# A change to a kernel

A Trainium2 kernel in raw Bass. Each change is traced through the code before it is run; then its result is given, and at the end why.

## The inputs

The reference program's inputs, by name, type and shape:

~~~text
x: float32 [50000, 128]
src: int32 [50000]
dst: int32 [50000]
L0_gnn_coeffs_t: float32 [3]
L0_gnn_lin_weight: float32 [3, 128, 128]
L0_gnn_lin_bias: float32 [3, 128]
L0_gnn_att_src: float32 [3, 1, 4, 32]
L0_gnn_att_dst: float32 [3, 1, 4, 32]
L1_gnn_W1: float32 [256, 128]
L1_gnn_b1: float32 [128]
L1_gnn_W2: float32 [128, 1]
L1_gnn_b2: float32 [1]
L1_gnn_Wl: float32 [128, 128]
L1_gnn_bl: float32 [128]
~~~

## The kernel

This version passes the check below. Parts that the changes do not touch are left out, as marked.

~~~python
import concourse.bass as bass
from concourse import mybir
from contextlib import ExitStack
F32 = mybir.dt.float32
I32 = mybir.dt.int32
ALU = mybir.AluOpType
ACT = mybir.ActivationFunctionType
AX = mybir.AxisListType
P = 128
N = 50000
E = 50000
D = 128
# ... lines 13 to 18 left out
EC = 14
T = 2 * EC * -(-E // (P * 2 * EC))
ECHUNKS = T // EC
SLOTS = EC + 1
# ... lines 23 to 26 left out
NC = 10
# ... lines 28 to 31 left out
NGROUP = 3
NGROUPS = -(-NC // NGROUP)
assert ECHUNKS % 2 == 0 and NGROUPS == 4
assert 0 < T - NCHUNKS * NC <= NGROUP
assert ((NCHUNKS - 2) // NB * NB + 2 + NB) * NC <= T + 2 * EC
# ... lines 37 to 39 left out
AGG = D + 2
RADIX = max(P, T)
def wait_past(eng, sem, value):
    if isinstance(value, int) and value <= 0:
        return
    eng.wait_ge(sem, value)
# ... lines 46 to 83 left out
class Mem:
    def __init__(self, nc, ctx):
        self.nc, self.ctx = nc, ctx
    def sb(self, name, shape, dt=F32):
        return self.ctx.enter_context(self.nc.sbuf_tensor(name, shape, dt))
    def ps(self, name, banks=1):
        return self.ctx.enter_context(self.nc.psum_tensor(name, [P, 512 * banks], F32))
# ... lines 91 to 94 left out
class Const:
    def __init__(self, m):
        self.ident = m.sb("ident", [P, P])
        self.ones = m.sb("ones", [P, P])
        self.before = m.sb("before", [P, P])
# ... lines 100 to 103 left out
        self.w1_dst = m.sb("w1_dst", [P, D])
        self.b1 = m.sb("b1", [P, D])
        self.w2 = m.sb("w2", [P, D])
        self.b2 = m.sb("b2", [P, 1])
# ... lines 108 to 126 left out
def constants(nc, m, k, coeffs, lin_weight, lin_bias, att_src, att_dst, w1, b1, w2, b2, wl, bl):
# ... lines 128 to 134 left out
    ps_w = m.ps("ps_w")
    ps_b = m.ps("ps_b")
# ... lines 137 to 139 left out
    with nc.Block() as block:
        @block.sync
        def _(sp):
            loads = [
# ... lines 144 to 147 left out
                (mix[:, :], coeffs.unsqueeze(0).to_broadcast([P, SLICES])),
                (k.w1_src[:, :], w1[0:D, :]),
                (k.w1_dst[:, :], w1[D:2 * D, :]),
                (k.b1[:, :], b1.unsqueeze(0).to_broadcast([P, D])),
                (k.w2[:, :], w2.rearrange("d one -> one d").to_broadcast([P, D])),
                (k.b2[:, :], b2.unsqueeze(0).to_broadcast([P, 1])),
                (k.wl[:, :], wl[:, :]),
                (k.bl[:, :], bl.unsqueeze(0).to_broadcast([P, D])),
# ... lines 156 to 162 left out
        def _(pool):
            wait_apart(pool, k.pool_past, filled, 1)
            nc.gpsimd.affine_select(out=k.ident[:, :], in_=k.ones[:, :], pattern=[[-1, P]], compare_op=ALU.is_equal,
# ... lines 166 to 174 left out
        def _(v):
# ... lines 176 to 194 left out
            v.tensor_copy(eye_att[:, 0:D], k.ident[:, :])
# ... lines 196 to 205 left out
def edges_in(nc, m, k, e, src, dst, flag):
# ... lines 207 to 210 left out
    ps_f = m.ps("ps_fall")
    blank, loaded, step, counted = m.sem("edges_blank"), m.sem("edges_loaded"), m.sem("falls_step"), m.sem("falls_counted")
    with nc.Block() as block:
        @block.sync
        def _(sp):
            wait_apart(sp, k.sp_past, blank, 1)
            loads = [
                (e.src[0:P - 1, 0:T], src[0:LAST_FULL].rearrange("(p t) -> p t", t=T)),
                (e.src[P - 1:P, 0:REST], src[LAST_FULL:E].unsqueeze(0)),
                (e.dst[0:P - 1, :], dst[0:LAST_FULL].rearrange("(p t) -> p t", t=T)),
                (e.dst[P - 1:P, 0:REST], dst[LAST_FULL:E].unsqueeze(0)),
                (prev[0:1, 1:T], dst[0:T - 1].unsqueeze(0)),
                (prev[1:P - 1, :], dst[T - 1:LAST_FULL - 1].rearrange("(p t) -> p t", t=T)),
                (prev[P - 1:P, 0:REST + 1], dst[LAST_FULL - 1:E].unsqueeze(0)),
# ... lines 225 to 247 left out
def edges_sorted(nc, m, k, e, flag, by_low, by_dst):
# ... lines 249 to 260 left out
    ps_c = m.ps("ps_count")
    ps_e = m.ps("ps_before")
# ... lines 263 to 344 left out
def k_ones(k, n):
    return k.ones[:, 0:1].to_broadcast([P, n])
# ... lines 347 to 390 left out
        ins = v.bn_stats(stats[0:parts, j, :], x(j))
# ... lines 392 to 403 left out
def nodes_in(nc, m, k, e, x, by_src, by_dst, pairs):
# ... lines 405 to 409 left out
    turned = [m.sb(f"turned{i}", [P, NGROUP, P]) for i in range(2)]
# ... lines 411 to 414 left out
    ps_t = [m.ps(f"ps_t{i}") for i in range(2)]
    ps_a = [m.ps(f"ps_a{i}") for i in range(2)]
    ps_b = [m.ps(f"ps_b{i}") for i in range(2)]
    ps_e = m.ps("ps_e")
    ps_s = m.ps("ps_s")
# ... lines 420 to 424 left out
    norm_done, turn_done, turn_kept, mul_done, mul_kept = (
# ... lines 426 to 436 left out
    with nc.Block() as block:
# ... lines 438 to 467 left out
        def _(v):
# ... lines 469 to 509 left out
            def keep(ch, g):
# ... lines 511 to 513 left out
                v.tensor_tensor(src_rows[ch.buf][0:p, j:j + n, :], ps_a[b][0:p, 0:n * XT].rearrange("p (j f) -> p j f", j=n),
                                k.proj_bias[0:p, 0:XT].unsqueeze(1).to_broadcast([p, n, XT]), op=ALU.add)
                v.tensor_tensor(pair_rows[ch.buf][0:p, j:j + n, D:PAIR],
                                ps_b[b][0:p, 0:n * D].rearrange("p (j f) -> p j f", j=n),
                                k.b1[0:p, :].unsqueeze(1).to_broadcast([p, n, D]), op=ALU.add).then_inc(mul_kept, 1)
            def keep_scores(ch):
# ... lines 520 to 522 left out
                v.tensor_tensor(e_scores[:, 0:cols, :], ps_s[:, 0:cols * HEADS].rearrange("p (j f) -> p j f", j=cols),
                                small[ch.buf][:, 6, NC:NC + cols].unsqueeze(2).to_broadcast([P, cols, HEADS]),
                                op=ALU.mult).then_inc(e_read, 1)
                v.wait_ge(e_read, ch.c + 1)
                v.tensor_tensor(dst_rows[ch.buf][:, 0:cols, D:XD], e_scores[:, 0:cols, :],
                                k.proj_bias[:, XT:XT + HEADS].unsqueeze(1).to_broadcast([P, cols, HEADS]),
                                op=ALU.add).then_inc(e_kept, 1)
            def body(now, _1, soon):
                if soon:
                    statistics(soon)
                for g in range(NGROUPS):
                    if now and g < now.groups():
                        keep(now, g)
# ... lines 536 to 543 left out
        def _(act):
            def turn(ch, g):
# ... lines 546 to 549 left out
                act.activation(turned[b][:, 0:n, 0:p], ps_t[b][:, 0:n * D].rearrange("p (j f) -> p j f", j=n)[:, :, 0:p],
                               ACT.Copy).then_inc(turn_kept, 1)
# ... lines 552 to 556 left out
            def norm(ch, g):
                p, s = ch.parts, small[ch.buf]
                q, b, j0, n = ch.group(g)
                for j in range(j0, j0 + n):
                    act.activation(src_rows[ch.buf][0:p, j, 0:D], pair_rows[ch.buf][0:p, j, 0:D], ACT.Relu,
                                   bias=s[0:p, 7, j:j + 1], scale=s[0:p, 6, j:j + 1])
                j0, n = edge_group(ch, g)
                for j in range(j0, j0 + n):
                    ins = act.activation(centred[ch.buf][:, j, :], dst_rows[ch.buf][:, j, 0:D], ACT.Relu,
                                         bias=s[:, 8, NC + j:NC + j + 1])
                ins.then_inc(norm_done, 1)
            def body(now, next_, soon):
# ... lines 569 to 571 left out
                for g in range(NGROUPS):
# ... lines 573 to 576 left out
                    if soon and g == 1:
                        act.wait_ge(varied, soon.c + 1)
                        for p, t in sections(soon):
                            ins = act.activation(small[soon.buf][0:p, 5, t], small[soon.buf][0:p, 4, t], ACT.Sqrt,
                                                 bias=k.eps[0:p, :])
# ... lines 582 to 584 left out
        def _(pe):
            def turn_over(ch, g):
# ... lines 587 to 589 left out
                wait_past(pe, turn_kept, q - 1)
                for i in range(n):
                    ins = pe.transpose(ps_t[b][:, i * D:i * D + p], src_rows[ch.buf][0:p, j + i, 0:D], k.ident[0:p, 0:p])
# ... lines 593 to 595 left out
                for i in range(n):
                    ins = pe.transpose(ps_e[:, i * D:(i + 1) * D], centred[ch.buf][:, j + i, :], k.ident[:, :])
                ins.then_inc(e_turn_done, 1)
            def multiply(ch, g):
                p = ch.parts
                q, b, j, n = ch.group(g)
                pe.wait_ge(turn_kept, q + 1)
                wait_past(pe, mul_kept, q - 1)
                for i in range(n):
                    pe.matmul(ps_a[b][0:p, i * XT:(i + 1) * XT], turned[b][:, i, 0:p], k.proj[:, 0:XT], start=True, stop=True)
                    ins = pe.matmul(ps_b[b][0:p, i * D:(i + 1) * D], turned[b][:, i, 0:p], k.w1_src[:, :], start=True, stop=True)
# ... lines 607 to 626 left out
def attention(nc, m, k, e, by_src, by_dst, pairs, h_rev, sums, joint):
    HALF = EC // 2
# ... lines 629 to 635 left out
    score_in = m.sb("score_in", [P, HEADS, SLOTS])
    reset_in = m.sb("reset_in", [P, HEADS, SLOTS])
    peak = m.sb("peak", [P, HEADS, SLOTS])
    gap = m.sb("gap", [P, 2, HEADS, EC])
    fade = m.sb("fade", [P, HEADS, SLOTS])
    weight = m.sb("weight", [P, HEADS, SLOTS])
    total = m.sb("total", [P, HEADS, SLOTS])
    over = m.sb("over", [P, HEADS, EC])
    fades = m.sb("fades", [P, D, SLOTS])
    part = m.sb("part", [P, D, SLOTS])
    acc = m.sb("acc", [P, D, SLOTS])
# ... lines 647 to 653 left out
    turned = [m.sb(f"at_turned{i}", [P, HALF, P]) for i in range(2)]
    zeros = m.sb("zeros", [P, EC * AGG])
    ps_t = [m.ps(f"at_ps_t{i}", 2) for i in range(2)]
    ps_p = [m.ps(f"at_ps_p{i}", 2) for i in range(2)]
# ... lines 658 to 661 left out
    zeroed, ready, set_up = m.sem("at_zeroed"), m.sem("at_indices"), m.sem("at_set_up")
# ... lines 663 to 665 left out
    norm_done, turn_done, turn_kept, mul_done, rows_done, scanned = (
# ... lines 667 to 671 left out
    with nc.Block() as block:
# ... lines 673 to 698 left out
        def _(sp):
            wait_apart(sp, k.sp_past, set_up, 1)
# ... lines 701 to 718 left out
        def _(v):
# ... lines 720 to 729 left out
            v.memset(zeros[:, :], 0.0).then_inc(set_up, 1)
            v.wait_ge(set_up, 1)
            def chunk(c, b, turn):
# ... lines 733 to 739 left out
                v.tensor_copy(score_in[:, :, 0:1], peak[:, :, EC:SLOTS])
                v.tensor_copy(weight[:, :, 0:1], total[:, :, EC:SLOTS])
                v.tensor_copy(part[:, :, 0:1], acc[:, :, EC:SLOTS])
                v.tensor_copy(reset_in[:, :, 1:SLOTS], e.reset[:, cols].unsqueeze(1).to_broadcast([P, HEADS, EC])).then_inc(step, 1)
# ... lines 744 to 748 left out
                v.scalar_tensor_tensor(out=score_in[:, :, 1:SLOTS], in0=score[:, :, :], scalar=SLOPE, in1=score[:, :, :],
# ... lines 750 to 755 left out
                v.tensor_tensor(score[:, :, :], peak[:, :, 0:EC], reset_in[:, :, 1:SLOTS], op=ALU.add).then_inc(step, 1)
                v.tensor_tensor(gap[:, 1, :, :], score_in[:, :, 1:SLOTS], peak[:, :, 1:SLOTS], op=ALU.subtract)
                at(4)
                v.tensor_tensor(gap[:, 0, :, :], score[:, :, :], peak[:, :, 1:SLOTS], op=ALU.subtract).then_inc(gaps, 1)
# ... lines 760 to 763 left out
                v.tensor_tensor(part[:, :, 1:SLOTS].rearrange("p (h f) j -> p h f j", h=HEADS),
                                xs[:, :, 0:D].rearrange("p j (h f) -> p h f j", h=HEADS),
                                weight[:, :, 1:SLOTS].unsqueeze(2).to_broadcast([P, HEADS, CH, EC]),
                                op=ALU.mult).then_inc(step, 1)
                v.wait_ge(scanned, 3 * c + 2)
                v.tensor_scalar(over[:, :, :], total[:, :, 1:SLOTS], 1e-16, None, op0=ALU.add).then_inc(step, 1)
# ... lines 770 to 776 left out
                v.tensor_tensor(mixed[:, :, :].rearrange("p j (h f) -> p h f j", h=HEADS),
                                acc[:, :, 1:SLOTS].rearrange("p (h f) j -> p h f j", h=HEADS),
                                score[:, :, :].unsqueeze(2).to_broadcast([P, HEADS, CH, EC]),
# ... lines 780 to 800 left out
                v.tensor_tensor(caught[:, :, :], acc[:, :, 1:SLOTS], mark.unsqueeze(1).to_broadcast([P, D, EC]), op=ALU.mult)
                v.tensor_tensor(few[:, 0, :, :], peak[:, :, 1:SLOTS], mark.unsqueeze(1).to_broadcast([P, HEADS, EC]), op=ALU.mult)
                v.tensor_tensor(few[:, 1, :, :], total[:, :, 1:SLOTS], mark.unsqueeze(1).to_broadcast([P, HEADS, EC]),
# ... lines 804 to 812 left out
                for half in range(2):
                    js = slice(half * HALF, half * HALF + HALF)
                    v.wait_ge(mul_done, 2 * c + half + 1)
                    v.tensor_tensor(out[:, js, D:PAIR], ps_p[half][:, 0:HALF * D].rearrange("p (j f) -> p j f", j=HALF),
                                    k.b1[:, :].unsqueeze(1).to_broadcast([P, HALF, D]), op=ALU.add).then_inc(rows_done, 1)
# ... lines 818 to 820 left out
            v.tensor_copy(joint["tail"][:, D + HEADS:D + 2 * HEADS], total[:, :, EC]).then_inc(set_up, 1)
            v.wait_ge(set_up, 2)
        @block.scalar
        def _(act):
            def chunk(c, b, turn):
                act.wait_ge(gaps, c + 1)
                act.activation(fade[:, :, 1:SLOTS], gap[:, 0, :, :], ACT.Exp).then_inc(fade_done, 1)
                act.activation(weight[:, :, 1:SLOTS], gap[:, 1, :, :], ACT.Exp).then_inc(weight_done, 1)
                act.wait_ge(fade_done, c + 1)
                act.activation(fades[:, :, :].rearrange("p (h f) j -> p h f j", h=HEADS),
                               fade[:, :, :].unsqueeze(2).to_broadcast([P, HEADS, CH, SLOTS]), ACT.Copy).then_inc(spread, 1)
                act.wait_ge(varied, c + 1)
                act.activation(small[:, 5, :], small[:, 4, :], ACT.Sqrt, bias=k.eps[:, :]).then_inc(rooted, 1)
# ... lines 834 to 837 left out
                for half in range(2):
                    for j in range(half * HALF, (half + 1) * HALF):
                        ins = act.activation(h_rows[b][:, EC - 1 - j, :], out_rows[b][:, j, 0:D], ACT.Relu,
                                             bias=small[:, 7, j:j + 1], scale=small[:, 6, j:j + 1])
                    ins.then_inc(norm_done, 1)
                for half in range(2):
                    act.wait_ge(turn_done, 2 * c + half + 1)
                    wait_past(act, mul_done, 2 * c + half - 1)
                    act.activation(turned[half][:, :, :], ps_t[half][:, 0:HALF * P].rearrange("p (j f) -> p j f", j=HALF),
                                   ACT.Copy).then_inc(turn_kept, 1)
            edge_chunks(act, chunk)
        @block.tensor
        def _(pe):
            def chunk(c, b, turn):
                for half in range(2):
                    pe.wait_ge(norm_done, 2 * c + half + 1)
                    wait_past(pe, turn_kept, 2 * c + half - 1)
                    for i in range(HALF):
                        ins = pe.transpose(ps_t[half][:, i * P:(i + 1) * P], h_rows[b][:, EC - 1 - (half * HALF + i), :], k.ident[:, :])
                    ins.then_inc(turn_done, 1)
                for half in range(2):
                    pe.wait_ge(turn_kept, 2 * c + half + 1)
                    wait_past(pe, rows_done, 2 * c + half - 1)
                    for i in range(HALF):
                        ins = pe.matmul(ps_p[half][:, i * D:(i + 1) * D], turned[half][:, i, :], k.w1_src[:, :], start=True, stop=True)
                    ins.then_inc(mul_done, 1)
            edge_chunks(pe, chunk)
def joints(nc, m, k, e, x, pairs, h_rev, joint):
# ... lines 866 to 869 left out
    same = [m.sb(f"j_same{i}", [P, 2, P]) for i in range(2)]
# ... lines 871 to 887 left out
    ps_k = m.ps("j_ps_k")
    ps_m = m.ps("j_ps_m", 2)
    ps_s = m.ps("j_ps_s", 1)
    ps_h = m.ps("j_ps_h")
    step, turned, peaks, weighed, gathered, out, stage, muls, acts = (
# ... lines 893 to 895 left out
    keyed, indexed, masked, summed, normed_, h_kept, ready = (
# ... lines 897 to 899 left out
    with nc.Block() as block:
        @block.vector
        def _(v):
# ... lines 903 to 918 left out
            v.wait_ge(turned, 1)
            keys = ps_k[:, 0:2 * P].rearrange("p (a f) -> p a f", a=2)
            for i in range(2):
                link(v.tensor_scalar(same[i][:, :, :], keys, key[:, i:i + 1], None, op0=ALU.is_equal))
            v.sem_inc(masked, 1)
            for i in range(2):
                link(v.tensor_scalar(pen[:, :, :], same[i][:, :, :], -1.0, BIG, op0=ALU.add, op1=ALU.mult))
                v.wait_ge(peaks, 1)
                link(v.tensor_tensor(cand[:, :, :], ps_m[:, :].rearrange("p (h a) -> p h a", h=HEADS),
                                     pen[:, :, :].rearrange("p a f -> p (a f)").unsqueeze(1).to_broadcast([P, HEADS, 2 * P]), op=ALU.add))
# ... lines 929 to 932 left out
            for i in range(2):
                v.tensor_tensor(scaled[:, i, 0:D].rearrange("p (h f) -> p h f", h=HEADS),
                                part[i][:, 0:D].rearrange("p (h f) -> p h f", h=HEADS),
                                fac[:, i, :].unsqueeze(2).to_broadcast([P, HEADS, CH]), op=ALU.mult)
                link(v.tensor_tensor(scaled[:, i, D:W], part[i][:, D + HEADS:D + 2 * HEADS], fac[:, i, :], op=ALU.mult))
            v.sem_inc(stage, 1)
            v.tensor_tensor(scrap[:, :], same[0][:, 0, :], k.upto[:, :], op=ALU.mult)
            link(v.tensor_reduce(cnt[:, 1:2], same[1][:, 0, :], AX.X, ALU.max))
# ... lines 941 to 955 left out
            for i in range(2):
# ... lines 957 to 959 left out
                link(v.tensor_tensor(rows[i][:, 0:D].rearrange("p (h f) -> p h f", h=HEADS),
                                     got[:, 0:D].rearrange("p (h f) -> p h f", h=HEADS),
                                     fac[:, i, :].unsqueeze(2).to_broadcast([P, HEADS, CH]), op=ALU.mult))
                link(v.tensor_tensor(rows[i][:, 0:D], rows[i][:, 0:D], xrow[i][:, 0:D], op=ALU.add))
            norm_stats(v, lambda j: rows[j][:, 0:D], stats, P, range(2)).then_inc(normed_, 1)
            norm_moments(v, stats, small, normed_, 0, P, 2)
            link(v.scalar_tensor_tensor(out=small[:, 4, :], in0=small[:, 3, :], scalar=0.25, in1=small[:, 2, :],
                                        op0=ALU.mult, op1=ALU.add))
            v.sem_inc(stage, 1)
            v.wait_ge(acts, 1)
            link(v.reciprocal(small[:, 6, :], small[:, 5, :]))
            link(v.scalar_tensor_tensor(out=small[:, 7, :], in0=small[:, 0, :], scalar=-0.5, in1=small[:, 6, :],
                                        op0=ALU.mult, op1=ALU.mult))
            v.sem_inc(stage, 1)
            v.wait_ge(muls, 2)
            for i in range(2):
                link(v.tensor_copy(hT[i][:, :], ps_h[:, i * P:(i + 1) * P]))
            v.sem_inc(stage, 1)
            v.wait_ge(muls, 4)
            for i in range(2):
                link(v.tensor_tensor(rows[i][:, D:PAIR], ps_h[:, 256 + i * D:256 + (i + 1) * D], k.b1[:, :], op=ALU.add))
            v.sem_inc(ready, 1)
        @block.scalar
        def _(act):
            act.wait_ge(stage, 1)
            act.activation(fac[:, :, :], fac[:, :, :], ACT.Exp).then_inc(weighed, 1)
            act.wait_ge(stage, 3)
            act.activation(small[:, 5, :], small[:, 4, :], ACT.Sqrt, bias=k.eps[:, :]).then_inc(acts, 1)
            act.wait_ge(stage, 4)
            for i in range(2):
                act.activation(h[i][:, :], rows[i][:, 0:D], ACT.Relu, bias=small[:, 7, i:i + 1],
                               scale=small[:, 6, i:i + 1]).then_inc(h_kept, 1)
        @block.tensor
        def _(pe):
            pe.wait_ge(keyed, 1)
            for i in range(2):
                ins = pe.transpose(ps_k[:, i * P:(i + 1) * P], key[:, i:i + 1].to_broadcast([P, P]), k.ident[:, :])
            ins.then_inc(turned, 1)
            for hd in range(HEADS):
                for i in range(2):
                    ins = pe.transpose(ps_m[:, (2 * hd + i) * P:(2 * hd + i + 1) * P],
                                       part[i][:, D + hd:D + hd + 1].to_broadcast([P, P]), k.ident[:, :])
            ins.then_inc(peaks, 1)
            pe.wait_ge(masked, 1)
            pe.wait_ge(stage, 2)
            for i in range(2):
                for j in range(2):
                    ins = pe.matmul(ps_s[:, i * W:(i + 1) * W], same[j][:, i, :], scaled[:, j, :], start=(j == 0), stop=(j == 1))
            ins.then_inc(summed, 1)
            for i in range(2):
                pe.wait_ge(h_kept, 2)
                pe.transpose(ps_h[:, i * P:(i + 1) * P], h[i][:, :], k.ident[:, :]).then_inc(muls, 1)
            pe.wait_ge(stage, 5)
            for i in range(2):
                pe.matmul(ps_h[:, 256 + i * D:256 + (i + 1) * D], hT[i][:, :], k.w1_src[:, :], start=True, stop=True).then_inc(muls, 1)
        @block.gpsimd
        def _(pool):
            wait_apart(pool, k.pool_past, indexed, 1)
            for i in range(2):
                pool.indirect_dma_start(xrow[i][:, :], None, x[:, :],
                                        bass.IndirectOffsetOnAxis(key_at[i][:, 0:1], 0)).then_inc(gathered, 16)
            wait_apart(pool, k.pool_past, ready, 1)
            for i in range(2):
                pool.indirect_dma_start(pairs[:, :], bass.IndirectOffsetOnAxis(put[i][:, 0:1], 0), rows[i][:, :], None,
                                        bounds_check=N - 1, oob_is_err=False).then_inc(out, 16)
            pool.indirect_dma_start(h_rev.rearrange("p t f -> (p t) f"), bass.IndirectOffsetOnAxis(h_put[:, 0:1], 0),
                                    h[1][:, :], None, bounds_check=P * T - 1, oob_is_err=False).then_inc(out, 16)
            wait_apart(pool, k.pool_past, out, 48)
        @block.sync
        def _(sp):
            wait_apart(sp, k.sp_past, h_kept, 2)
            sp.dma_start(h_rev[:, 0:1, :].rearrange("p one f -> p (one f)"), h[0][:, :]).then_inc(tails_out, 16)
            wait_apart(sp, k.sp_past, tails_out, 16)
def messages(nc, m, k, e, halves, h_rev, sums):
    TG = 4
    tgroups = [(j, min(TG, EC - j)) for j in range(0, EC, TG)]
    NT = len(tgroups)
    VG = 3
    vgroups = [(j, min(VG, EC - j)) for j in range(0, EC, VG)]
    NV = len(vgroups)
    h_in = [m.sb(f"me_h{i}", [P, EC, D]) for i in range(2)]
    prod = [m.sb(f"me_prod{i}", [P, EC, D]) for i in range(2)]
    out = [m.sb(f"me_out{i}", [P, EC, AGG]) for i in range(2)]
    at_in = [m.sb(f"me_at{i}", [P, EC], I32) for i in range(2)]
# ... lines 1044 to 1050 stand in the diff
    cnt = [m.sb(f"me_cnt{i}", [P, EC]) for i in range(2)]
    once = m.sb("me_once", [P, EC])
    less = m.sb("me_less", [P, EC])
# ... lines 1054 to 1064 stand in the diff
    ready, set_up, ends_in, keep_in, scanned = (m.sem("me_indices"), m.sem("me_set_up"), m.sem("me_ends_in"),
                                                m.sem("me_keep_in"), m.sem("me_scanned"))
    turn_done, turn_kept, q_done, q_kept, r_done, r_kept = (m.sem("me_turn_done"), m.sem("me_turn_kept"), m.sem("me_q_done"),
                                                            m.sem("me_q_kept"), m.sem("me_r_done"), m.sem("me_r_kept"))
    step, dotted, masked, msg_done, to_done, v_done, v_kept, free = (
        m.sem("me_step"), m.sem("me_dotted"), m.sem("me_masked"), m.sem("me_msg_done"), m.sem("me_to_done"),
        m.sem("me_v_done"), m.sem("me_v_kept"), m.sem("me_out_free"))
    STEPS = 3 + NT
    PER = EC // 2
    assert NT % 2 == 0
    def chunks_but_last(eng, body):
        body(0, 0, 0)
        body(1, 1, 0)
        with eng.Fori(1, ECHUNKS // 2 - 1) as k:
            body(2 * k, 0, k)
            body(2 * k + 1, 1, k)
        body(ECHUNKS - 2, 0, ECHUNKS // 2 - 1)
        body(ECHUNKS - 1, 1, ECHUNKS // 2 - 1, after=False)
    with nc.Block() as block:
        @block.gpsimd
        def _(pool):
            def pick(b, j):
                pool.indirect_dma_start(prod[b][:, j, :], None, halves[:, :],
                                        bass.IndirectOffsetOnAxis(at_in[b][:, j:j + 1], 0)).then_inc(picked[b], 16)
            def add(c, b, j):
                wait_apart(pool, k.pool_past, added[j % 2], 16 * (PER * c + j // 2))
                pool.indirect_dma_start(sums[j % 2][:, :], bass.IndirectOffsetOnAxis(at_out[b][:, j:j + 1], 0),
                                        out[b][:, j, :], None, compute_op=ALU.add).then_inc(added[j % 2], 16)
            def chunk(c, b, ahead=True):
                if ahead:
                    wait_apart(pool, k.pool_past, ready, c + 3)
                    pick(b, 0)
                wait_apart(pool, k.pool_past, v_kept, NV * c + NV)
                wait_apart(pool, k.pool_past, to_done, c + 1)
                for j in range(EC):
                    add(c, b, j)
                    if ahead and j + 1 < EC:
                        pick(b, j + 1)
            for b in range(2):
                wait_apart(pool, k.pool_past, ready, b + 1)
                for j in range(EC):
                    pick(b, j)
            chunk(0, 0)
            chunk(1, 1)
            with pool.Fori(1, ECHUNKS // 2 - 1) as t:
                chunk(2 * t, 0)
                chunk(2 * t + 1, 1)
            chunk(ECHUNKS - 2, 0, ahead=False)
            chunk(ECHUNKS - 1, 1, ahead=False)
            for b in range(2):
                wait_apart(pool, k.pool_past, added[b], 16 * PER * ECHUNKS)
        @block.sync
        def _(sp):
            def chunk(c, b, turn):
                wait_apart(sp, k.sp_past, ends_in, c - 1)
                sp.dma_start(h_in[b][:, :, :], h_rev[:, bass.ds(c * EC, EC), :]).then_inc(landed[b], 16)
            edge_chunks(sp, chunk)
        @block.vector
        def _(v):
            def indices(c, b):
                v.tensor_copy(keys[b][:, :], e.key_rev[:, bass.ds(c * EC, EC)])
                v.tensor_copy(at_in[b][:, :], e.pick_rev[:, bass.ds(c * EC, EC)]).then_inc(ready, 1)
            def match(c, b):
                for g, (j0, n) in enumerate(tgroups):
                    v.wait_ge(r_done, NT * c + g + 1)
                    if g == 0:
# ... lines 1131 to 1137 stand in the diff
            for b in range(2):
                indices(b, b)
            v.memset(keep[:, :, 0:1], 0.0)
            v.memset(xn[1][:, :, :], 0.0)
            v.memset(msg[:, :, D + 1:AGG], 1.0).then_inc(set_up, 1)
            v.wait_ge(set_up, 1)
            match(0, 0)
            def chunk(c, b, turn, after=True):
                base = c * STEPS
                def at(n):
                    v.wait_ge(step, base + n)
                wait_past(v, scanned, c)
                v.wait_ge(ends_in, c + 1)
# ... lines 1151 to 1157 stand in the diff
                v.tensor_scalar(once[:, :], cnt[b][:, :], 1.0, None, op0=ALU.is_equal)
                v.tensor_scalar(less[:, :], keys[b][:, :], k.trash[:, :], None, op0=ALU.subtract).then_inc(step, 1)
                at(2)
                v.tensor_tensor(to_f[:, :], once[:, :], less[:, :], op=ALU.mult).then_inc(step, 1)
                if after:
                    match(c + 1, 1 - b)
                at(3)
                if not (isinstance(c, int) and c < 2):
                    for table in range(2):
                        v.wait_ge(added[table], 16 * PER * (c - 1))
                v.tensor_scalar(at_out[b][:, :], to_f[:, :], k.trash[:, :], None, op0=ALU.add).then_inc(to_done, 1)
                v.wait_ge(picked[b], 16 * EC * (turn + 1))
                z = prod[b]
# ... lines 1171 to 1177 stand in the diff
                                           in1=k.w2[:, :].unsqueeze(1).to_broadcast([P, n, D]), op0=ALU.max,
                                           op1=ALU.mult).then_inc(step, 1)
                at(3 + NT)
                v.tensor_reduce(logit[:, :], z[:, :, :], AX.X, ALU.add).then_inc(dotted, 1)
                v.wait_ge(dotted, c + 1)
# ... lines 1183 to 1191 stand in the diff
            def spread(c, b, turn):
                act.wait_ge(landed[b], 16 * (turn + 1))
                wait_past(act, scanned, c)
                act.activation(ends[:, :, 1:SLOTS].rearrange("p f j -> p j f"), h_in[b][:, :, :], ACT.Copy).then_inc(ends_in, 1)
                act.activation(keep[:, :, 1:SLOTS], e.go_on_rev[:, bass.ds(c * EC, EC)].unsqueeze(1).to_broadcast([P, D, EC]),
                               ACT.Copy).then_inc(keep_in, 1)
            spread(0, 0, 0)
            def chunk(c, b, turn, after=True):
# ... lines 1200 to 1219 stand in the diff
        def _(pe):
# ... lines 1221 to 1238 stand in the diff
                for g, (j, n) in enumerate(tgroups):
# ... lines 1240 to 1257 stand in the diff
    x1 = [m.sb(f"no_x{i}", [P, NC, D]) for i in range(NB_OUT)]
    sum_a = [m.sb(f"no_a{i}", [P, NC, AGG]) for i in range(NB_OUT)]
    sum_b = [m.sb(f"no_b{i}", [P, NC, AGG]) for i in range(NB_OUT)]
    mixed = [m.sb(f"no_mixed{i}", [P, NC, D]) for i in range(NB_OUT)]
    turned = [m.sb(f"no_turned{i}", [P, NGROUP, P]) for i in range(2)]
    stats = [m.sb(f"no_stats{i}", [P, NC, 6]) for i in range(NB_OUT)]
    small = [m.sb(f"no_small{i}", [P, 12, NC]) for i in range(NB_OUT)]
    ps_t = [m.ps(f"no_ps_t{i}") for i in range(2)]
    ps_y = [m.ps(f"no_ps_y{i}") for i in range(2)]
    landed = m.sems("no_landed", NB_OUT)
    stored = m.sems("no_stored", NB_OUT)
    moments, varied, rooted, scaled, biased, norm_done = (m.sem("no_moments"), m.sem("no_varied"), m.sem("no_rooted"),
                                                          m.sem("no_scaled"), m.sem("no_biased"), m.sem("no_norm_done"))
    summed, step, mixed_done, turn_done, turn_kept, mul_done, y_done, clipped, res_done = (
        m.sem("no_summed"), m.sem("no_step"), m.sem("no_mixed_done"), m.sem("no_turn_done"), m.sem("no_turn_kept"),
        m.sem("no_mul_done"), m.sem("no_y_done"), m.sem("no_clipped"), m.sem("no_res_done"))
    STEPS = 3
    with nc.Block() as block:
        @block.sync
        def _(sp):
            def body(now, *ahead):
                coming = ahead[-1]
                if coming:
                    wait_apart(sp, k.sp_past, stored[coming.buf], 16 * coming.turn)
                    for to, table, width in ((x1, pairs, D), (sum_a, sums[0], AGG), (sum_b, sums[1], AGG)):
                        sp.dma_start(to[coming.buf][0:coming.parts, 0:coming.tiles, :],
                                     coming.rows(table, slice(0, width))).then_inc(landed[coming.buf], 16)
                if now:
                    wait_apart(sp, k.sp_past, res_done, now.c + 1)
                    sp.dma_start(now.rows(out, slice(0, D)), x1[now.buf][0:now.parts, 0:now.tiles, :]).then_inc(stored[now.buf], 16)
            node_chunks(sp, body, lead=NB_OUT - 2, buffers=NB_OUT)
            for h in range(NB_OUT):
                wait_apart(sp, k.sp_past, stored[h], 16 * uses(h, NB_OUT))
        @block.gpsimd
        def _(pool):
            def body(now, _1, _2, _3, coming):
                if coming:
                    p, n, a = coming.parts, coming.tiles, sum_a[coming.buf]
                    wait_apart(pool, k.pool_past, landed[coming.buf], 48 * (coming.turn + 1))
                    pool.tensor_tensor(a[0:p, 0:n, :], a[0:p, 0:n, :], sum_b[coming.buf][0:p, 0:n, :], op=ALU.add).then_inc(summed, 1)
                if now:
                    p, n, r = now.parts, now.tiles, x1[now.buf]
                    wait_apart(pool, k.pool_past, clipped, now.c + 1)
                    pool.tensor_tensor(r[0:p, 0:n, :], sum_a[now.buf][0:p, 0:n, 0:D], r[0:p, 0:n, :],
                                       op=ALU.add).then_inc(res_done, 1)
            node_chunks(pool, body, lead=4, buffers=NB_OUT)
        @block.vector
        def _(v):
            def stats_of(ch, g):
                q, b, j, n = ch.group(g)
                ins = norm_stats(v, lambda j: x1[ch.buf][0:ch.parts, j, :], stats[ch.buf], ch.parts, range(j, j + n))
                if g == ch.groups() - 1:
                    ins.then_inc(moments, 1)
            def mix(ch, g):
                p, s = ch.parts, small[ch.buf]
                q, b, j0, n = ch.group(g)
                for j in range(j0, j0 + n):
                    ins = v.scalar_tensor_tensor(out=mixed[ch.buf][0:p, j, :], in0=sum_a[ch.buf][0:p, j, 0:D],
                                                 scalar=s[0:p, 10, j:j + 1], in1=mixed[ch.buf][0:p, j, :], op0=ALU.mult,
                                                 op1=ALU.add)
                ins.then_inc(mixed_done, 1)
            def finish(ch, g):
                q, b, j, n = ch.group(g)
                v.wait_ge(mul_done, q + 1)
                v.tensor_tensor(sum_a[ch.buf][0:ch.parts, j:j + n, 0:D],
                                ps_y[b][0:ch.parts, 0:n * D].rearrange("p (j f) -> p j f", j=n),
                                k.bl[0:ch.parts, :].unsqueeze(1).to_broadcast([ch.parts, n, D]), op=ALU.add).then_inc(y_done, 1)
            def scales(ch, part):
                p, n, s, a = ch.parts, ch.tiles, small[ch.buf], sum_a[ch.buf]
                st = stats[ch.buf][0:p, 0:n, :]
                if part == 0:
                    v.wait_ge(moments, 3 * ch.c + 1)
                    v.tensor_tensor(s[0:p, 0, 0:n], st[:, :, 1], st[:, :, 4], op=ALU.add)
                    v.tensor_tensor(s[0:p, 1, 0:n], st[:, :, 1], st[:, :, 4], op=ALU.subtract)
                    v.tensor_tensor(s[0:p, 2, 0:n], st[:, :, 2], st[:, :, 5], op=ALU.add).then_inc(moments, 1)
                elif part == 1:
                    v.wait_ge(moments, 3 * ch.c + 2)
                    v.tensor_tensor(s[0:p, 3, 0:n], s[0:p, 1, 0:n], s[0:p, 1, 0:n], op=ALU.mult)
                    v.tensor_scalar(s[0:p, 2, 0:n], s[0:p, 2, 0:n], 1.0 / D, None, op0=ALU.mult).then_inc(moments, 1)
                    v.wait_ge(summed, ch.c + 1)
# ... lines 1338 to 1374 left out
        def _(act):
            def turn(ch, g):
# ... lines 1377 to 1380 left out
                act.activation(turned[b][:, 0:n, 0:p], ps_t[b][:, 0:n * P].rearrange("p (j f) -> p j f", j=n)[:, :, 0:p],
                               ACT.Copy).then_inc(turn_kept, 1)
            def root(ch):
                p, n, s = ch.parts, ch.tiles, small[ch.buf]
                act.wait_ge(varied, ch.c + 1)
                act.activation(s[0:p, 5, 0:n], s[0:p, 4, 0:n], ACT.Sqrt, bias=k.eps[0:p, :]).then_inc(rooted, 1)
# ... lines 1387 to 1390 left out
            def norm(ch, g):
                p, s = ch.parts, small[ch.buf]
                q, b, j0, n = ch.group(g)
                for j in range(j0, j0 + n):
                    ins = act.activation(mixed[ch.buf][0:p, j, :], x1[ch.buf][0:p, j, :], ACT.Relu,
                                         bias=s[0:p, 7, j:j + 1], scale=s[0:p, 6, j:j + 1])
# ... lines 1397 to 1413 left out
        def _(pe):
            def multiply(ch, g):
                p = ch.parts
                q, b, j, n = ch.group(g)
                pe.wait_ge(turn_kept, q + 1)
                wait_past(pe, y_done, q - 1)
                for i in range(n):
                    y = ps_y[b][0:p, i * D:(i + 1) * D]
                    ins = pe.matmul(y, turned[b][:, i, 0:p], k.wl[:, :], start=True, stop=True)
                ins.then_inc(mul_done, 1)
            def turn_over(ch, g):
# ... lines 1425 to 1427 left out
                wait_past(pe, turn_kept, q - 1)
                for i in range(n):
                    ins = pe.transpose(ps_t[b][:, i * P:i * P + p], mixed[ch.buf][0:p, j + i, :], k.ident[0:p, 0:p])
# ... lines 1431 to 1442 left out
def program(nc, x, src, dst, coeffs, lin_weight, lin_bias, att_src, att_dst, w1, b1, w2, b2, wl, bl, out):
# ... lines 1444 to 1449 left out
    sums = [scratch(f"sums{i}", [P * T, AGG]) for i in range(2)]
    by_low, by_key = (scratch(name, [P * T, 2], I32) for name in ("edges_by_low", "edges_by_dst"))
    with ExitStack() as outer:
# ... lines 1453 to 1461 left out
        run(constants, coeffs, lin_weight, lin_bias, att_src, att_dst, w1, b1, w2, b2, wl, bl)
# ... lines 1463 to 1487 left out
~~~

## The check

Each version is built for the chip and then run in the instruction-level simulator with its race detector on. The run must end, and the outputs must be finite and agree with the reference within bounds. A version can fail by a data race, a semaphore race, a deadlock, NaN or inf, wrong values, a read of memory that it has not written, or a refusal by the build. The simulator fills memory that was never written with NaN and refuses most reads of bytes that still belong to an earlier tile.

## Change 1, to the kernel above

~~~diff
--- before.py
+++ after.py
@@ -1044,7 +1044,6 @@
     at_out = [m.sb(f"me_to{i}", [P, EC], I32) for i in range(2)]
     keys = [m.sb(f"me_keys{i}", [P, EC]) for i in range(2)]
     ends = m.sb("me_ends", [P, D, SLOTS])
-    keep = m.sb("me_keep", [P, D, SLOTS])
     xn = [m.sb(f"me_xn{i}", [P, D, SLOTS]) for i in range(2)]
     turned = [m.sb(f"me_turned{i}", [P, TG, P]) for i in range(2)]
     same = [m.sb(f"me_same{i}", [P, EC, P]) for i in range(2)]
@@ -1054,11 +1053,14 @@
     to_f = m.sb("me_to_f", [P, EC])
     logit = m.sb("me_logit", [P, EC])
     msg = m.sb("me_msg", [P, EC, AGG])
-    mask = m.sb("me_mask", [P, EC])
-    ps_t = [m.ps(f"me_ps_t{i}") for i in range(2)]
-    ps_q = [m.ps(f"me_ps_q{i}") for i in range(2)]
-    ps_r = [m.ps(f"me_ps_r{i}") for i in range(2)]
-    ps_v = [m.ps(f"me_ps_v{i}") for i in range(2)]
+    ps_t = m.ps("me_ps_t")
+    ps_q = m.ps("me_ps_q")
+    ps_r = m.ps("me_ps_r")
+    ps_v = m.ps("me_ps_v")
+    held = m.ps("me_held", 4)
+    keep = held[:, 0:D * SLOTS].rearrange("p (f j) -> p f j", f=D)
+    mask = held[:, D * SLOTS:D * SLOTS + EC]
+    assert D * SLOTS + EC <= 4 * 512
     landed = m.sems("me_landed", 2)
     picked = m.sems("me_picked", 2)
     added = m.sems("me_added", 2)
@@ -1131,7 +1133,7 @@
                         wait_past(v, v_done, NV * (c - 1))
                     for i in range(n):
                         j = j0 + i
-                        ins = v.scalar_tensor_tensor(out=same[b][:, j, :], in0=ps_r[g % 2][:, i * P:(i + 1) * P],
+                        ins = v.scalar_tensor_tensor(out=same[b][:, j, :], in0=ps_r[:, i * P:(i + 1) * P],
                                                      scalar=keys[b][:, j:j + 1], in1=k.upto[:, :],
                                                      op0=ALU.is_equal, op1=ALU.mult, accum_out=cnt[b][:, j:j + 1])
                     ins.then_inc(r_kept, 1)
@@ -1151,7 +1153,7 @@
                 v.tensor_copy(ends[:, :, 0:1], xn[1 - b][:, :, EC:SLOTS]).then_inc(step, 1)
                 v.wait_ge(keep_in, c + 1)
                 at(1)
-                v.tensor_tensor_scan(xn[b][:, :, :].rearrange("p f j -> p (f j)"), keep[:, :, :].rearrange("p f j -> p (f j)"),
+                v.tensor_tensor_scan(xn[b][:, :, :].rearrange("p f j -> p (f j)"), held[:, 0:D * SLOTS],
                                      ends[:, :, :].rearrange("p f j -> p (f j)"), 0.0, op0=ALU.mult,
                                      op1=ALU.add).then_inc(scanned, 1)
                 v.wait_ge(r_kept, NT * (c + 1))
@@ -1171,7 +1173,7 @@
                 for g, (j, n) in enumerate(tgroups):
                     js = slice(j, j + n)
                     v.wait_ge(q_done, NT * c + g + 1)
-                    v.tensor_tensor(z[:, js, :], z[:, js, :], ps_q[g % 2][:, 0:n * D].rearrange("p (j f) -> p j f", j=n),
+                    v.tensor_tensor(z[:, js, :], z[:, js, :], ps_q[:, 0:n * D].rearrange("p (j f) -> p j f", j=n),
                                     op=ALU.add).then_inc(q_kept, 1)
                     v.wait_ge(q_kept, NT * c + g + 1)
                     v.scalar_tensor_tensor(out=z[:, js, :], in0=z[:, js, :], scalar=0.0,
@@ -1183,9 +1185,9 @@
                 indices(c + 2, b)
                 v.wait_ge(masked, c + 1)
                 wait_past(v, v_done, NV * c)
-                v.tensor_copy(msg[:, :, D:D + 1], mask[:, :].unsqueeze(2))
+                v.tensor_copy(msg[:, :, D:D + 1], mask.unsqueeze(2))
                 v.tensor_tensor(msg[:, :, 0:D], xn[b][:, :, 1:SLOTS].rearrange("p f j -> p j f"),
-                                mask[:, :].unsqueeze(2).to_broadcast([P, EC, D]), op=ALU.mult).then_inc(msg_done, 1)
+                                mask.unsqueeze(2).to_broadcast([P, EC, D]), op=ALU.mult).then_inc(msg_done, 1)
             chunks_but_last(v, chunk)
         @block.scalar
         def _(act):
@@ -1200,20 +1202,20 @@
                 for g, (j, n) in enumerate(tgroups):
                     act.wait_ge(turn_done, NT * c + g + 1)
                     wait_past(act, q_done, NT * c + g - 1)
-                    act.activation(turned[g % 2][:, 0:n, :], ps_t[g % 2][:, 0:n * P].rearrange("p (j f) -> p j f", j=n),
+                    act.activation(turned[g % 2][:, 0:n, :], ps_t[:, 0:n * P].rearrange("p (j f) -> p j f", j=n),
                                    ACT.Copy).then_inc(turn_kept, 1)
                 if after:
                     spread(c + 1, 1 - b, turn + b)
                 act.wait_ge(dotted, c + 1)
                 wait_past(act, msg_done, c)
-                act.activation(mask[:, :], logit[:, :], ACT.Sigmoid, bias=k.b2[:, :]).then_inc(masked, 1)
+                act.activation(mask, logit[:, :], ACT.Sigmoid, bias=k.b2[:, :]).then_inc(masked, 1)
                 if not (isinstance(c, int) and c < 2):
                     for table in range(2):
                         act.wait_ge(added[table], 16 * PER * (c - 1))
                 for g, (j, n) in enumerate(vgroups):
                     q = NV * c + g
                     act.wait_ge(v_done, q + 1)
-                    act.activation(out[b][:, j:j + n, :], ps_v[(NV * b + g) % 2][:, 0:n * AGG].rearrange("p (j f) -> p j f", j=n),
+                    act.activation(out[b][:, j:j + n, :], ps_v[:, 0:n * AGG].rearrange("p (j f) -> p j f", j=n),
                                    ACT.Copy).then_inc(v_kept, 1)
             chunks_but_last(act, chunk)
         @block.tensor
@@ -1221,18 +1223,18 @@
             def rows_of_keys(c, b):
                 pe.wait_ge(ready, c + 1)
                 for g, (j, n) in enumerate(tgroups):
-                    wait_past(pe, r_kept, NT * c + g - 1)
+                    wait_past(pe, r_kept, NT * c + g)
                     for i in range(n):
-                        ins = pe.transpose(ps_r[g % 2][:, i * P:(i + 1) * P], keys[b][:, j + i:j + i + 1].to_broadcast([P, P]),
+                        ins = pe.transpose(ps_r[:, i * P:(i + 1) * P], keys[b][:, j + i:j + i + 1].to_broadcast([P, P]),
                                            k.ident[:, :])
                     ins.then_inc(r_done, 1)
             rows_of_keys(0, 0)
             def chunk(c, b, turn, after=True):
                 def turn_over(g):
                     j, n = tgroups[g]
-                    wait_past(pe, turn_kept, NT * c + g - 1)
+                    wait_past(pe, turn_kept, NT * c + g)
                     for i in range(n):
-                        ins = pe.transpose(ps_t[g % 2][:, i * P:(i + 1) * P], xn[b][:, :, 1 + j + i], k.ident[:, :])
+                        ins = pe.transpose(ps_t[:, i * P:(i + 1) * P], xn[b][:, :, 1 + j + i], k.ident[:, :])
                     ins.then_inc(turn_done, 1)
                 pe.wait_ge(scanned, c + 1)
                 turn_over(0)
@@ -1240,18 +1242,18 @@
                     if g + 1 < NT:
                         turn_over(g + 1)
                     pe.wait_ge(turn_kept, NT * c + g + 1)
-                    wait_past(pe, q_kept, NT * c + g - 1)
+                    wait_past(pe, q_kept, NT * c + g)
                     for i in range(n):
-                        ins = pe.matmul(ps_q[g % 2][:, i * D:(i + 1) * D], turned[g % 2][:, i, :], k.w1_dst[:, :], start=True, stop=True)
+                        ins = pe.matmul(ps_q[:, i * D:(i + 1) * D], turned[g % 2][:, i, :], k.w1_dst[:, :], start=True, stop=True)
                     ins.then_inc(q_done, 1)
                     if g == 1 and after:
                         rows_of_keys(c + 1, 1 - b)
                 pe.wait_ge(msg_done, c + 1)
                 for g, (j, n) in enumerate(vgroups):
                     q = NV * c + g
-                    wait_past(pe, v_kept, q - 1)
+                    wait_past(pe, v_kept, q)
                     for i in range(n):
-                        ins = pe.matmul(ps_v[(NV * b + g) % 2][:, i * AGG:(i + 1) * AGG], same[b][:, j + i, :], msg[:, j + i, :], start=True, stop=True)
+                        ins = pe.matmul(ps_v[:, i * AGG:(i + 1) * AGG], same[b][:, j + i, :], msg[:, j + i, :], start=True, stop=True)
                     ins.then_inc(v_done, 1)
             chunks_but_last(pe, chunk)
 def nodes_out(nc, m, k, pairs, sums, out):
~~~

### Trace

1. The diff, hunk by hunk.
 - `keep` leaves SBUF.
 - `mask` leaves SBUF; `ps_t`, `ps_q`, `ps_r`, `ps_v` go from two one-bank tensors each to one; `held` takes four banks and carries `keep` (columns 0..1919) and `mask` (1920..1933).
 - `match` on VectorE reads the one `ps_r`.
 - The scan reads `held[:, 0:D * SLOTS]`.
 - The q loop on VectorE reads the one `ps_q`.
 - `msg` is built from `mask` in PSUM.
 - ScalarE copies from `ps_t` and `ps_v` and writes `mask` into PSUM.
 - TensorE waits of `rows_of_keys` and `turn_over` go from `g - 1` to `g`.
 - TensorE waits before the q matmuls go from `g - 1` to `g`, and before the v matmuls from `q - 1` to `q`.

2. Space. Before: 4 tensors × 2 banks = 8. After: 4 × 1 + 4 = 8 banks, 16 KiB per partition, exactly PSUM. `D * SLOTS + EC` = 128 × 15 + 14 = 1934, within 2048, so the assert holds. The widest group in `ps_t`, `ps_q` and `ps_r` is 4 × 128 = 512 columns, one bank. In `ps_v` it is 3 × 130 = 390. The space closes, and SBUF only shrinks.

3. Are the new operands legal? `keep` is written by `v.memset(keep[:, :, 0:1], 0.0)` on VectorE and by `act.activation(keep[:, :, 1:SLOTS], ...)` on ScalarE; `mask` is written by ScalarE. All are fp32, and the Trainium skill's page on PSUM allows 4-byte writes from both engines. The same page allows a VectorE instruction at most one tensor input from PSUM. The scan pairs `held` with `ends` in SBUF; the `msg` multiply pairs `xn[b]` in SBUF with `mask`; `match` pairs `ps_r` with `k.upto` in SBUF. No GpSimd or DMA line touches `held`. These operands close.

4. Who writes `held` before the first read? Column 0 of each run of 15 comes from the memset, earlier on VectorE with `set_up` waited on. Columns 1..14 come from `spread(0, 0, 0)`, and the scan does `v.wait_ge(keep_in, c + 1)`. `mask` is read after `v.wait_ge(masked, c + 1)`. Every byte is written before its read.

5. Do ScalarE and VectorE meet in a bank of `held`? In the steady state, `spread(c + 1)` waits for `scanned` to reach c + 1, so the scan of chunk c is over. ScalarE's `mask` write waits for `dotted` at c + 1 and, through `msg_done` at c, for the previous read. VectorE next touches `held` after `masked`. Chunk c + 1's later ScalarE work needs `turn_done` for that chunk, hence its scan, which VectorE issues after the `msg` of chunk c.
 At the start it is different: `wait_past(act, scanned, c)` with c = 0 returns at once, and the first `spread` waits only for `landed[0]`. VectorE's memset of column 0 lies in the same four banks, and nothing orders it against ScalarE's write of columns 1..14. The bytes are disjoint. The memset stands behind four 14-element copies, while the ScalarE write stands behind a DMA of 128 × 14 × 128 × 4 = 917,504 bytes, so an overlap in time is possible in principle but unlikely. This stays a possible bank conflict.

6. `ps_t` with one bank: `turn_over(g)` waits for `turn_kept` at 4c + g, so group g - 1 has been copied out. For c = 0: g = 0 waits for nothing; g = 1 waits for 1, which ScalarE gives after `turn_done` at 1 with `wait_past(act, q_done, -1)` passing. For g = 2, 2 is needed; ScalarE's second copy needs `q_done` at 0. For g = 3, 3 is needed; ScalarE's third copy needs `q_done` at 1, and the q matmul of group 0 has been issued by then. By itself this bank neither races nor blocks.

7. `ps_v`: group q waits for `v_kept` at q, and ScalarE's copy of q - 1 waits only for `v_done` at q and for `added`, both reachable. `ps_r` for chunk 0: `rows_of_keys(0, 0)` runs g = 0..3 with waits 0, 1, 2, 3 on `r_kept`, and `match(0, 0)` on VectorE raises `r_kept` to 4. After this `r_done` = 4 and `r_kept` = 4.

8. `ps_q`: NT = 4, from 14 slots in groups of 4, 4, 4, 2. TensorE in chunk 0 at g = 0: `wait_past(pe, q_kept, 0)` returns, the matmuls go out, `q_done` = 1. At g = 1: `turn_over(2)`, `turn_kept` at 2, then `wait_past(pe, q_kept, 1)`. Formerly that value was 0. Can VectorE give `q_kept` = 1 here?

9. VectorE in chunk 0: it copies `ends`, scans, waits for `r_kept` at 4, computes `once`, `less` and `to_f`, then meets `if after: match(c + 1, 1 - b)`, that is `match(1, 1)`. This stands before the q loop and begins with `v.wait_ge(r_done, NT * c + g + 1)` = 4 + 0 + 1 = 5. The only increments of `r_done` are in `rows_of_keys`; it stands at 4 after chunk 0's rows.

10. Where does `r_done` reach 5? In `rows_of_keys(1, 1)`, called by TensorE under `if g == 1 and after:`, which follows the g = 1 matmuls and so also the wait for `q_kept` at 1. VectorE increments `q_kept` only in its q loop, after `match(1, 1)`. So TensorE waits for VectorE's q group 0, and VectorE waits for TensorE's key rows of chunk 1. Both queues are held on their waits, and no other engine increments `q_kept` or `r_done`.

11. Could another path free it? `after` defaults to true in `body(0, 0, 0)`, so neither branch is skipped. ScalarE may go on with turns and `spread(1, ...)`, then stops at `dotted` at 1, which VectorE sets later still. The cycle stands in the first chunk, on every schedule.

12. Weighing: the unordered memset of step 5 depends on timing, with disjoint bytes and a long DMA in front of the second write. The cycle of steps 8 to 10 needs no timing. Operands, space and the other narrowed banks close. The forecast is that `messages` stops in chunk 0, with TensorE at `q_kept` >= 1 and VectorE at `r_done` >= 5.

Verdict before the run: it deadlocks (chance of passing: 2 in 100).

### Result

The version failed with a data race.

~~~text
PsumBankConflict: PSUM bank conflict (core 0): Activation WRITE(me_held) and the earlier DVE WRITE(me_held) both use PSUM bank 4, partitions 0-31, and nothing orders them: the earlier instruction is DVE instruction #3144 and engine Activation is only synchronized with DVE instructions through #3139.
Prior Instruction I-6404 : DVE Memset out=[dt.float32@me_held_set:[[2048, 128], [15, 128]]] mode=Const constant=0 
Current Instruction I-6859 : ACT Activation out=[dt.float32@me_held_set+1:[[2048, 128], [15, 128], [1, 14]]] in=[dt.float32@e_go_on_rev_set:[[392, 128], [0, 128], [1, 14]], 0, 1, 0] func=ActivationFunctionType.Copy  update:S[me_keep_in]++1
~~~

## Trying a fix

Step 5 found it: #3144, the `keep` memset, and `spread(0, 0, 0)` share bank 4, while Activation knows DVE only through #3139. `set_up` must gate `spread`. Steps 8 to 10 hold too: chunk c + 1's key rows must precede the `q_kept` wait at g = 1.

~~~diff
--- before.py
+++ after.py
@@ -1198,4 +1198,5 @@
                 act.activation(keep[:, :, 1:SLOTS], e.go_on_rev[:, bass.ds(c * EC, EC)].unsqueeze(1).to_broadcast([P, D, EC]),
                                ACT.Copy).then_inc(keep_in, 1)
+            act.wait_ge(set_up, 1)
             spread(0, 0, 0)
             def chunk(c, b, turn, after=True):
@@ -1247,5 +1248,5 @@
                         ins = pe.matmul(ps_q[:, i * D:(i + 1) * D], turned[g % 2][:, i, :], k.w1_dst[:, :], start=True, stop=True)
                     ins.then_inc(q_done, 1)
-                    if g == 1 and after:
+                    if g == 0 and after:
                         rows_of_keys(c + 1, 1 - b)
                 pe.wait_ge(msg_done, c + 1)
~~~

`set_up` is raised by a VectorE memset behind the `keep` memset and needs nothing from ScalarE, so the first `spread` is ordered and cannot block. With the rows after q group 0, `match` gets `r_done` 5 to 8, and `q_kept` follows. Their `ready` and `r_kept` counts come from earlier work or from `match` itself. All eight banks stay. The risk is a second conflict, or a cycle through `picked` or `added`; recounting finds neither. Chance of passing: 90 in 100.

The patched version passed the check.

The run confirms that the message is gone and that the check passes with `held` and all single banks kept; nothing was run on a chip. Both hunks ran together, so neither is proven alone. The patch cures the conflict. It gives up the first `spread`'s overlap with setup; the `ends` copy waits too, although only `keep` needs it. "must precede" is too strong: VectorE could instead run `match` after its q group 0.

## Why change 1 failed

The deciding rule comes from the check and the skill's PSUM page: two engines may not use one bank within the same group of 32 partitions unordered, even on disjoint bytes. Before the change `keep` lay in SBUF, where these two engine writes, on disjoint bytes, do not conflict.

The page gives `PSUM_COLLISION` for simultaneous accesses to one bank and quadrant. A chip is exposed whenever the two writes overlap; whether they would was not run.

The trace in hindsight. Step 5 found the exact pair, but called the overlap "possible in principle but unlikely", and step 12 set it aside because it "depends on timing". The message speaks of what one engine "is only synchronized with", so for the check the missing order suffices and the 917,504-byte load in front does not matter.

Program order also shows which fault comes first. VectorE's chunk 0 scan waits for `keep_in`, which that very ScalarE write raises; `match(1, 1)`, where VectorE would block, comes after the scan. The conflict is therefore met before the cycle.

The cycle of steps 8 to 10 holds in the printed code. No run showed it, since the conflict stopped the simulation first. Step 11 errs on ScalarE, though not on the cycle: with TensorE held at `q_kept` at 1 only `turn_over(0)` to `turn_over(2)` have been issued, so ScalarE stops at `turn_done` at 4 and reaches neither `spread(1, ...)` nor `dotted`. The patched version no longer has the cycle: `rows_of_keys` is called before TensorE waits for `q_kept` at 1.

To carry over. When a buffer moves from SBUF to PSUM, check that any two accesses by different engines to one bank and the same group of 32 partitions, reads included, are ordered, even on disjoint bytes. Setup and the first trip need their own look, because waits for earlier trips pass at once there. If a deadlock is also found, see whether a blocked engine must first wait on the conflicting access.
